# A change to a kernel

A Trainium2 kernel in raw Bass. Each change is traced through the code before it is run; then its result is given, and at the end why.

## The kernel

This version passes the check below. Parts that the changes do not touch are left out, as marked.

~~~python
from contextlib import ExitStack
from itertools import count
import numpy as np
import concourse.bass as bass
from concourse import mybir
F32 = mybir.dt.float32
BF16 = mybir.dt.bfloat16
ALU = mybir.AluOpType
ACT = mybir.ActivationFunctionType
AX = mybir.AxisListType
P = 128
BATCH, SEQ, D = 4, 1024, 128
TOKENS = BATCH * SEQ
BT = 512
TPB = BT // P
# ... lines 16 to 37 left out
    def __init__(self, engine, sem, start=0):
        self.engine, self.sem, self.start, self.n = engine, sem, start, 0
# ... lines 40 to 57 left out
        PS = ctx.enter_context(nc.psum_tensor("PS", [P, 8, BT], F32))
# ... lines 59 to 122 left out
        self.X, self.XN, self.XNT, self.IDN, self.PS, self.PW = (g[k] for k in ("X", "XN", "XNT", "IDN", "PS", "PW"))
# ... lines 124 to 297 left out
        IDN, PS, XNT = self.g["IDN"], self.g["PS"], self.g["XNT"]
# ... lines 299 to 340 left out
        PS, W = self.g["PS"], self.W
# ... lines 342 to 402 left out
        PS, h = self.g["PS"], self.HELD
# ... lines 404 to 429 left out
    IDN, PS, QQ, KK, V, O = (g[k] for k in ("IDN", "PS", "QQ", "KK", "V", "O"))
# ... lines 431 to 489 left out
    def store(engine, n, h, pairs=(0, 1)):
# ... lines 491 to 733 left out
def ffn0(nc, a, g, output, coming, next_norm):
    X, XN, XNT, IDN, PS, PW = (g[k] for k in ("X", "XN", "XNT", "IDN", "PS", "PW"))
# ... lines 736 to 738 left out
    FT = HID // P
# ... lines 740 to 1200 left out
    X, XN, XNT, IDN, PS = (g[k] for k in ("X", "XN", "XNT", "IDN", "PS"))
# ... lines 1202 to 1527 left out
class Front:
    def __init__(self, a, g, sb, sem):
        self.a, self.g = a, g
        FT = F1 // P
# ... lines 1532 to 1651 left out
        else:
            dve.wait_ge(self.s_slot, b + 1)
            if b:
                dve.wait_ge(self.s_te, b)
            ch.link(dve.tensor_tensor(self.tb[:, :, :], bc(number, [[1, MAXT], [0, E1]]),
                                      bc(self.end[0:1, :], [[0, MAXT], [1, E1]]), ALU.is_ge))
            ch.link(dve.tensor_reduce(self.tf[:, :], self.tb[:, :, :], AX.X, ALU.add))
            dve.tensor_scalar(self.te[:, b, 0:MAXT], self.tf[:, :], float(E1 - 1), None, ALU.min).then_inc(self.s_te, 1)
        self.links += ch.n
    def zero(self, pool):
        pool.memset(self.eps[:, :], LN_EPS)
        pool.memset(self.sel[:, :, :, :], 0.0).then_inc(self.s_zero, 1)
        pool.wait_ge(self.s_zero, 1)
    def rstd(self, pool, m):
        u = m % 2
        pool.wait_ge(self.s_meanvar, TPB * m + TPB)
        pool.tensor_tensor(self.ve[:, u, :], self.mv[:, u, :, 1], self.eps[:, :], ALU.add).then_inc(self.s_vareps, 1)
        pool.wait_ge(self.s_vareps, m + 1)
        if m >= 2:
            pool.wait_ge(self.s_normed, TPB * (m - 1))
        pool.tensor_tensor(self.rs[:, u, :], self.ve[:, u, :], self.g["PW"][:, :], ALU.pow).then_inc(self.s_rstd, 1)
    def send(self, pool, b, i):
        n, k = KT * b + i // 2, i % 2
        if i == 0:
            pool.wait_ge(self.s_slot, b + 1)
        pool.indirect_dma_start(self.g["GT"][b], bass.IndirectOffsetOnAxis(self.slot[:, k, n:n + 1], 0),
                                self.g["XN"][:, n, :], None).then_inc(self.s_sc[b], 16)
    def turn(self, pe, m, bank, signal):
        pe.wait_ge(self.s_normed, TPB * m + TPB)
        for j in range(TPB):
            mm = pe.transpose(self.g["PS"][:, bank, j * P:(j + 1) * P], self.g["XN"][:, TPB * m + j, :], self.g["IDN"][:, :])
        mm.then_inc(signal, 1)
    def logits(self, pe, b, bank, signal):
        if b == 0:
            pe.wait_ge(self.s_g, 16 * 4)
        pe.wait_ge(self.s_copied, HALVES * (b + 1))
        for j in range(KT):
            t = KT * b + j
            mm = pe.matmul(self.g["PS"][:, bank, j * E1:(j + 1) * E1], self.g["XNT"][:, t * P:(t + 1) * P], self.gT[:, :],
                           start=True, stop=True)
        mm.then_inc(signal, 1)
    def ranks(self, pe, b, bank, signal):
        pe.wait_ge(self.s_tri, 1)
        pe.wait_ge(self.s_sel, b + 1)
        pe.matmul(self.g["PS"][:, bank, 0:self.SEL], self.trib[:, 0, :], self.sel[:, b, :, :].rearrange("p n e -> p (n e)"),
                  start=True, stop=False, skip_group_check=True)
        for j in range(KT):
            mm = pe.matmul(self.g["PS"][:, bank, E1 * (j + 1):self.SEL], self.trib[:, 1, :],
                           bc(self.sel[:, b, j, :], [[0, KT - j], [1, E1]]), start=False, stop=(j == KT - 1), skip_group_check=True)
        mm.then_inc(signal, 1)
    def prepare(self, act):
        act.wait_ge(self.s_g, 16 * 4)
        act.activation(self.trib[:, :, :], self.tri[:, :, :], ACT.Copy).then_inc(self.s_tri, 1)
    def copy(self, act, m, bank, filled):
        act.wait_ge(*filled)
        act.activation(self.g["XNT"][:, BT * m:BT * (m + 1)], self.g["PS"][:, bank, :], ACT.Copy).then_inc(self.s_copied, 1)
    def read_logits(self, act, b, bank, filled):
        act.wait_ge(*filled)
        if b:
            act.wait_ge(self.s_d, b)
        act.activation(self.lg[:, :, :].rearrange("p n e -> p (n e)"), self.g["PS"][:, bank, 0:KT * E1], ACT.Copy).then_inc(self.s_lread, 1)
    def exps(self, act, b):
        act.wait_ge(self.s_d, b + 1)
        act.activation(self.p[:, :, :], self.p[:, :, :], ACT.Exp).then_inc(self.s_e, 1)
    def read_ranks(self, act, b, bank, filled):
        act.wait_ge(*filled)
        if b:
            act.wait_ge(self.s_slot, b)
        act.activation(self.rk[:, :, :].rearrange("p n e -> p (n e)"), self.g["PS"][:, bank, 0:self.SEL], ACT.Copy).then_inc(self.s_rread, 1)
    def read(self, kind, i):
        return {"x": (self.s_copied, i + 1), "l": (self.s_lread, i + 1), "r": (self.s_rread, i + 1)}[kind]
def ffn1(nc, a, g, front, BEGIN, filled, out=None, next_norm=None):
    X, XN, XNT, IDN, PS, GT, YT = (g[k] for k in ("X", "XN", "XNT", "IDN", "PS", "GT", "YT"))
    FT = F1 // P
    B1, W2 = front.B1, front.W2
    TILES = BATCH * MAXT
    PAIRS = TILES // 2
    CHUNKS = [4] * 7 + [2]
    NC = len(CHUNKS)
    assert sum(CHUNKS) == MAXT
# ... lines 1732 to 1738 stand in the diff
    FILL, READ, EXPS, NORM, PART = {"x": (4, 6), "l": (8,), "r": (16,)}, {"x": (5, 7), "l": (10,), "r": (18,)}, 12, 2, (
        10, 12, 13, 14, 15, 18, 19, 20, 21)
    USES = sorted((BEGIN[b] + at, b, kind, i) for b in BEGIN for kind, ats in FILL.items() for i, at in enumerate(ats)
                  if BEGIN[b] + at >= 0)
    RATE, BURST, LANDING = 1.6, 1, 2.5
    def ready(what, b):
        if what == "send":
            return BEGIN[b] + PART[-1] + 1 if b in BEGIN else 0
        return MAXT // 2 * (b + 1) + 1
    PLAN, COMBINE, at = [], {}, 0.0
    todo = {}
    for step in range(2 * KT * 6):
        if step < 2 * KT:
            what, b = "send", 2
        elif todo.get(("send", 3), 0) < 2 * KT and (at >= ready("send", 3) or todo.get(("fetch", 0), 0) == 2 * KT):
            what, b = "send", 3
        else:
            what, b = "fetch", min(b for b in range(BATCH) if todo.get(("fetch", b), 0) < 2 * KT)
        i = todo.get((what, b), 0)
        todo[what, b] = i + 1
        at = max(at, ready(what, b))
        PLAN.append((what, b, i, min(int(at if step % BURST == 0 else PLAN[-1][3]), PAIRS)))
        if what == "fetch" and i % 2 and b < BATCH - 1:
            COMBINE[int(2 * (at + LANDING))] = (b, i // 2)
        at += 1 / RATE
    assert len(COMBINE) == (BATCH - 1) * KT and len(set(PLAN)) == 2 * KT * 6
    LOADS = {3: (0,), 4: (1, 2), 5: (3, 4), 6: (5, 6, 7)}
    TURN = {HEADS[c] // 2 - 3: c for c in range(2, len(HEADS))}
    with ExitStack() as ctx:
        sb, sem = stage(nc, ctx)
        g["USES"].append("f1")
        wall, b2, wt, slot, te = front.wall, front.b2, front.wt, front.slot, front.te
        xg = sb("f1_xg", [P, NC, TPB, D])
        xT = sb("f1_xT", [P, 2, BT])
        wb = sb("f1_wb", [P, WB, W2])
        hh = sb("f1_hh", [P, UB, 2, FT, P])
        yb = sb("f1_yb", [P, YR, TPB, D])
        yk = sb("f1_yk", [P, 2, KT, 2, D])
        acc = sb("f1_acc", [P, KT, D])
        (s_tr, s_xt, s_wc, s_up, s_h, s_dn, s_ev, s_ac, s_cl, s_ad) = (sem("f1_" + n) for n in (
            "x_turned", "x_copied", "w_copied", "up_done", "hidden", "down_done", "y_ready", "combined", "clipped", "x_added"))
        s_out = sem("f1_result_stored")
# ... lines 1781 to 1786 stand in the diff
                def rows(tensors, c):
                    b = c // NC
                    first = HEADS[c] - MAXT * b
                    return tensors[b][P * first:P * (first + SIZES[c]), :].rearrange("(t p) d -> p t d", p=P)
                def load(c):
                    b, k = divmod(c, NC)
                    sp.wait_ge(front.s_sc[b], 16 * 2 * KT)
                    if b:
                        sp.wait_ge(s_tr, c - NC + 1)
                    sp.dma_start(xg[:, k, 0:SIZES[c], :], rows(GT, c)).then_inc(s_xg[k], 16)
                def store(c):
                    sp.wait_ge(s_ev, HEADS[c] + SIZES[c])
                    sp.dma_start(rows(YT, c), yb[:, c % YR, 0:SIZES[c], :]).then_inc(s_ys[c % YR], 16)
                def result(b):
                    if out is not None:
                        sp.wait_ge(s_ad, HALVES * (b + 1))
                        sp.dma_start(out[b].rearrange("(t p) d -> p t d", p=P), X[:, KT * b:KT * (b + 1), :]).then_inc(s_out, 16)
                for c in range(NC):
                    load(c)
                for b in range(BATCH):
                    for k in range(NC):
                        store(NC * b + k)
                        if b + 1 < BATCH:
                            for k2 in LOADS.get(k, ()):
                                load(NC * (b + 1) + k2)
                    if b >= 2:
                        result(b - 2)
                result(BATCH - 2)
                result(BATCH - 1)
                for r in range(YR):
                    sp.wait_ge(s_ys[r], 16 * NC * BATCH // YR)
                if out is not None:
                    sp.wait_ge(s_out, 16 * BATCH)
            @block.tensor
            def _(pe):
                def routing(k):
                    for at, (pair, b, kind, i) in enumerate(USES):
                        if pair == k:
                            if at:
                                _, b0, kind0, i0 = USES[at - 1]
                                pe.wait_ge(*front.read(kind0, HALVES * b0 + i0 if kind0 == "x" else b0))
                            if kind == "x":
                                front.turn(pe, HALVES * b + i, SPARE, front.s_turned)
                            elif kind == "l":
                                front.logits(pe, b, SPARE, front.s_l)
                            else:
                                front.ranks(pe, b, SPARE, front.s_rk)
                def turn(c):
                    b, k = divmod(c, NC)
                    pe.wait_ge(s_xg[k], 16 * (b + 1))
                    if c >= 2:
                        pe.wait_ge(s_xt, c - 1)
                    for j in range(SIZES[c]):
                        mm = pe.transpose(PS[:, c % 2, j * P:(j + 1) * P], xg[:, k, j, :], IDN[:, :])
                    mm.then_inc(s_tr, 1)
                def up(k):
                    if k >= UB:
                        pe.wait_ge(s_h, k - UB + 1)
                    for t in range(2):
                        i = 2 * k + t
                        c = CHUNK[i]
                        j = i - HEADS[c]
                        pe.wait_ge(s_xt, c + 1)
                        pe.wait_ge(s_wc, i + 1)
                        for f in range(FT):
                            mm = pe.matmul(PS[:, 2 + k % UB, (FT * t + f) * P:(FT * t + f + 1) * P],
                                           wb[:, i % WB, f * P:(f + 1) * P], xT[:, c % 2, j * P:(j + 1) * P],
                                           start=True, stop=True)
                    mm.then_inc(s_up, 1)
                def second(i, f):
                    if i == len(pe_experts):
                        b, j = divmod(i, MAXT)
                        if j == 0:
                            pe.wait_ge(front.s_te, b + 1)
                        some = pe_expert[0:min(4, MAXT - j)]
                        pe.load(some, te[0:1, b, j:j + len(some)])
                        for r in some:
                            pe_experts.append(pe.snap(r, min_val=0, max_val=E1 - 1))
                    return wall[:, bass.ds(pe_experts[i], 1), W2 + f * P:W2 + (f + 1) * P].rearrange("p e c -> p (e c)")
                pe_expert, pe_experts = [pe.alloc_register(name=f"pe_expert{k}_{len(g['USES'])}") for k in range(4)], []
                def down(k):
                    pe.wait_ge(s_h, k + 1)
                    if k >= YB:
# ... lines 1870 to 1876 stand in the diff
                turn(0)
                turn(1)
                for k in range(AHEAD):
                    up(k)
                for k in range(PAIRS):
                    if k in TURN:
                        turn(TURN[k])
                    if k + AHEAD < PAIRS:
                        up(k + AHEAD)
                    down(k)
                    routing(k)
                if next_norm:
                    for n in range(next_norm.done):
                        if n:
                            pe.wait_ge(next_norm.copied, n)
                        else:
                            pe.wait_ge(*front.read("r", BATCH - 1))
                        next_norm.turn(pe, n, SPARE)
            @block.scalar
            def _(act):
                def routing(k):
                    for b, first in BEGIN.items():
                        if k - first in READ["x"]:
                            m = HALVES * b + READ["x"].index(k - first)
                            front.copy(act, m, SPARE, (front.s_turned, m + 1 - filled["x"]))
                        elif k - first in READ["l"]:
                            front.read_logits(act, b, SPARE, (front.s_l, b + 1 - filled["l"]))
                        elif k - first == EXPS:
                            front.exps(act, b)
                        elif k - first in READ["r"]:
                            front.read_ranks(act, b, SPARE, (front.s_rk, b + 1 - filled["r"]))
                def turned(c):
                    act.wait_ge(s_tr, c + 1)
                    if c >= 2:
                        act.wait_ge(s_up, HEADS[c - 1] // 2)
                    act.activation(xT[:, c % 2, 0:P * SIZES[c]], PS[:, c % 2, 0:P * SIZES[c]], ACT.Copy).then_inc(s_xt, 1)
                turned(0)
                turned(1)
                for k in range(PAIRS):
                    act.wait_ge(s_up, k + 1)
                    if k >= UB:
                        act.wait_ge(s_dn, k - UB + 1)
                    for t in range(2):
                        for f in range(FT):
                            ins = act.activation(hh[:, k % UB, t, f, :], PS[:, 2 + k % UB, (FT * t + f) * P:(FT * t + f + 1) * P],
                                                 ACT.Gelu, bias=wb[:, (2 * k + t) % WB, B1 + f:B1 + f + 1])
                    ins.then_inc(s_h, 1)
                    routing(k)
                    if k in TURN:
                        turned(TURN[k])
                if next_norm:
                    for n in range(next_norm.done):
                        next_norm.copy(act, n, SPARE)
            @block.gpsimd
            def _(pool):
                def fetch(b, j, k):
                    n = KT * b + j
                    if (j, k) == (0, 0):
                        for r in range(YR):
                            pool.wait_ge(s_ys[r], 16 * (NC // YR) * (b + 1))
                    if b >= 2 and k == 0:
                        pool.wait_ge(s_ac, 2 * (n - 2 * KT + 1))
                    pool.indirect_dma_start(yk[:, b % 2, j, k, :], None, YT[b],
                                            bass.IndirectOffsetOnAxis(slot[:, k, n:n + 1], 0)).then_inc(s_yk[b % 2][j], 16)
                for what, b, i, pair in PLAN:
                    if (what, b, i) == ("send", 2, 0 if 2 in BEGIN else 3):
                        for m in (6, 7):
                            front.rstd(pool, m)
                    if pair:
                        pool.wait_ge(s_ev, 2 * pair)
                    if what == "send":
                        front.send(pool, b, i)
                    else:
                        fetch(b, i // 2, i % 2)
                if next_norm:
                    for n in range(next_norm.done):
                        next_norm.rstd(pool, n)
            @block.vector
            def _(dve):
                def routing(k):
                    for b, first in BEGIN.items():
                        if 0 <= k - first < HALVES:
                            front.stats(dve, HALVES * b + k - first)
                        elif NORM <= k - first < NORM + HALVES:
                            front.normalise(dve, HALVES * b + k - first - NORM)
                        elif k - first in PART:
                            front.route(dve, b, PART.index(k - first))
                def weights(i):
                    b, k = divmod(i, MAXT)
                    if k % 4 == 0:
                        if k == 0:
                            dve.wait_ge(front.s_te, b + 1)
                        some = expert[0:min(4, MAXT - k)]
                        dve.load(some, te[0:1, b, k:k + len(some)])
                        for r in some:
                            experts.append(dve.snap(r, min_val=0, max_val=E1 - 1))
                    if i >= WB:
                        dve.wait_ge(s_ev, i - WB + 1)
                    dve.tensor_copy(wb[:, i % WB, :], wall[:, bass.ds(experts[i], 1), 0:W2].rearrange("p e c -> p (e c)")
                                    ).then_inc(s_wc, 1)
                def tile_out(i):
                    c = CHUNK[i]
                    j = i - HEADS[c]
# ... lines 1980 to 1986 stand in the diff
                    dve.wait_ge(s_yk[b % 2][j], 32 * (b // 2 + 1))
                    dve.scalar_tensor_tensor(acc[:, j, :], yk[:, b % 2, j, 0, :], wt[:, 0, n:n + 1], XN[:, n, :],
                                             ALU.mult, ALU.add).then_inc(s_ac, 1)
                    dve.wait_ge(s_ac, 2 * n + 1)
                    dve.scalar_tensor_tensor(acc[:, j, :], yk[:, b % 2, j, 1, :], wt[:, 1, n:n + 1], acc[:, j, :],
                                             ALU.mult, ALU.add).then_inc(s_ac, 1)
                    if j % TPB == TPB - 1:
                        rows = slice(j - TPB + 1, j + 1)
                        xb = X[:, n - TPB + 1:n + 1, :]
                        dve.wait_ge(s_ac, 2 * n + 2)
                        dve.tensor_scalar(acc[:, rows, :], acc[:, rows, :], 100.0, -100.0, ALU.min, ALU.max).then_inc(s_cl, 1)
                        dve.wait_ge(s_cl, n // TPB + 1)
                        dve.scalar_tensor_tensor(xb, acc[:, rows, :], 0.5, xb, ALU.mult, ALU.add).then_inc(s_ad, 1)
                expert, experts = [dve.alloc_register(name=f"expert{k}_{len(g['USES'])}") for k in range(4)], []
                dve.wait_ge(front.s_w, 16 * 6)
                for i in range(WB - 2):
                    weights(i)
                for k in range(PAIRS):
                    for i in (2 * k, 2 * k + 1):
                        if i + WB - 2 < TILES:
                            weights(i + WB - 2)
                    for i in (2 * k, 2 * k + 1):
                        tile_out(i)
                    for i in (2 * k, 2 * k + 1):
                        if i in COMBINE:
                            combine(*COMBINE[i])
                    routing(k)
                for i in sorted(COMBINE):
                    if i >= TILES:
                        combine(*COMBINE[i])
                if next_norm:
                    dve.wait_ge(s_ad, next_norm.done)
                    for n in range(next_norm.done + 1):
                        if n < next_norm.done:
                            next_norm.stats(dve, n)
                        if n:
                            next_norm.normalise(dve, n - 1)
                for j in range(KT):
                    combine(BATCH - 1, j)
                dve.wait_ge(s_ad, NBLK)
def causal(nc, a, g, front, ln):
    X, XNT, IDN, PS = (g[k] for k in ("X", "XNT", "IDN", "PS"))
    ITERS = BATCH * NP
    STEPS = [(qc, kt) for qc in range(HALVES) for kt in range(TPB * (qc + 1))]
    NS = len(STEPS)
    FIRST = [STEPS.index((qc, 0)) for qc in range(HALVES)]
    SLOTS = 4
    EARLY = [("t", t, 0) for t in range(TPB)]
    LATE = [[("t", t, c) for t in range(TPB, KT)] for c in range(HALVES)]
    PREP = [("q", 0), ("k", 0)] + EARLY + [("q", 1), ("k", 1)] + LATE[0] + LATE[1] + [("m", 0), ("v", 0), ("v", 1)]
    HOOK = [[], PREP[0:2], PREP[2:4], PREP[4:8], PREP[8:10], PREP[10:12], PREP[12:14], PREP[14:]]
    assert len(HOOK) == NBLK and [use for uses in HOOK for use in uses] == PREP
    RING = [
        ([EARLY[0]], [EARLY[1]], [EARLY[2]], [("q", 1), ("z", 1)]),
        ([EARLY[3]], [], [LATE[0][0]], [("k", 1)]),
        ([LATE[0][1]], [LATE[0][2]], [LATE[0][3]], [("z", 0)]),
        ([LATE[1][0], LATE[1][1]], [LATE[1][2]], [LATE[1][3]], [("v", 0), ("m", 0), ("v", 1)]),
        ([], [("y", 1)], [], [("q", 0), ("k", 0)]),
        ([], [("y", 0)], [], []),
    ]
    GROUPS, SLOT = len(RING), range(4)
    assert 2 * GROUPS == NS and sorted(u for parts in RING for x in parts for u in x if u[0] not in "zy") == sorted(PREP)
    def target(n, use):
        if use[0] in "zy":
            return n - use[1]
        return n + 2 if use in (("q", 0), ("k", 0)) else n + 1
    HOSTED = 3
    FILL = {(2, 1): ("x", 0), (2, 4): ("x", 1), (3, 1): ("l", 0), (6, 1): ("r", 0)}
    def uses(n, pair, part):
        of = [(target(n, use), use) for use in RING[pair][part] if 0 <= target(n, use) < ITERS]
        for b in range(HOSTED):
            if part == 3 and (n - NP * (b + 1), pair) in FILL:
                kind, i = FILL[n - NP * (b + 1), pair]
                of.append((n, (kind, HALVES * b + i if kind == "x" else b)))
        return of
    AHEAD = [(1, ("q", 0)), (1, ("k", 0))]
    def banks(use):
        return 2 if use[0] in "ty" else 1
    TAIL = [(ITERS - 1, ("z", 1)), (ITERS - 1, ("y", 1))]
    NUMBER, total = {}, 0
    for of in [(0, use) for use in PREP] + AHEAD + [of for n in range(ITERS) for pair in range(GROUPS) for part in SLOT
                                                    for of in uses(n, pair, part)] + TAIL:
        NUMBER[of] = total
        total += banks(of[1])
    QKS = [of for of in NUMBER if of[1][0] in "qk"]
    CAST = {of: i + 1 for i, of in enumerate(QKS)}
    ADDS = [0]
    for i in range(ITERS * NS):
        ADDS.append(ADDS[-1] + (STEPS[i % NS] != (1, 0)))
    CUTS = [0]
    for i in range(ITERS * NS):
        qc, kt = STEPS[i % NS]
        CUTS.append(CUTS[-1] + (kt >= qc * TPB))
    with ExitStack() as ctx:
        sb, sem = stage(nc, ctx)
        w = sb("ca_w", [P, 3, NP, P])
        wo = sb("ca_wo", [P, NP, D])
        braw = sb("ca_braw", [3 * NP, P])
        bias = sb("ca_bias", [P, 3, NP])
        bo = sb("ca_bo", [P, D])
        cb = sb("ca_cb", [P, D])
        later = sb("ca_later", [P, BT])
        raw = sb("ca_raw", [P, P])
        rows = sb("ca_rows", [P, P], BF16)
        ones = sb("ca_ones", [P, HD])
        Q = sb("ca_q", [P, 2, SEQ])
# ... lines 2093 to 2098 left out
        S = sb("ca_s", [P, HALVES, 2, BT])
# ... lines 2100 to 2121 left out
        for (_, use), num in NUMBER.items():
# ... lines 2123 to 2560 left out
~~~

## The check

Each version is built for the chip and then run in the instruction-level simulator with its race detector on. The run must end, and the outputs must be finite and agree with the reference within bounds. A version can fail by a data race, a semaphore race, a deadlock, NaN or inf, wrong values, a read of memory that it has not written, or a refusal by the build. The simulator fills memory that was never written with NaN and refuses most reads of bytes that still belong to an earlier tile.

## Change 1, to the kernel above

~~~diff
--- before.py
+++ after.py
@@ -1732,7 +1732,7 @@
     HEADS = [MAXT * b + sum(CHUNKS[:c]) for b in range(BATCH) for c in range(NC)]
     SIZES = CHUNKS * BATCH
     CHUNK = [c for c, size in enumerate(SIZES) for _ in range(size)]
-    UB, YB, WB, YR = 3, 2, 8, 4
+    UB, YB, WB, YR = 3, 4, 16, 4
     AHEAD = 2
     SPARE = 7
     assert BATCH == 4
@@ -1781,6 +1781,9 @@
         s_xg = [sem(f"f1_x_loaded{c}") for c in range(NC)]
         s_ys = [sem(f"f1_y_stored{r}") for r in range(YR)]
         s_yk = [[sem(f"f1_y_back{u}_{j}") for j in range(KT)] for u in range(2)]
+        def result_of(i):
+            at = i % (2 * YB)
+            return PS[:, 5 + at // TPB, at % TPB * D:(at % TPB + 1) * D]
         with nc.Block() as block:
             @block.sync
             def _(sp):
@@ -1870,7 +1873,7 @@
                         pe.wait_ge(s_ev, 2 * (k - YB + 1))
                     for t in range(2):
                         for f in range(FT):
-                            mm = pe.matmul(PS[:, 5 + k % YB, t * D:(t + 1) * D], hh[:, k % UB, t, f, :],
+                            mm = pe.matmul(result_of(2 * k + t), hh[:, k % UB, t, f, :],
                                            second(2 * k + t, f),
                                            start=(f == 0), stop=(f == FT - 1))
                     mm.then_inc(s_dn, 1)
@@ -1980,7 +1983,7 @@
                     if j == 0 and c >= YR:
                         dve.wait_ge(s_ys[c % YR], 16 * (c // YR))
                     dve.wait_ge(s_dn, i // 2 + 1)
-                    dve.tensor_tensor(yb[:, c % YR, j, :], PS[:, 5 + i // 2 % YB, i % 2 * D:(i % 2 + 1) * D],
+                    dve.tensor_tensor(yb[:, c % YR, j, :], result_of(i),
                                       b2[:, bass.ds(experts[i], 1), :].rearrange("p e c -> p (e c)"), ALU.add).then_inc(s_ev, 1)
                 def combine(b, j):
                     n = KT * b + j
~~~

### Trace

1. The hunks in order.
 - Constants: `YB` 2 to 4 and `WB` 8 to 16. These touch `wb`, its slots and lookahead, the `down` throttle on `s_ev`, and the `weights` throttle.
 - New `result_of(i)`: a PSUM view, bank `5 + at // TPB`, column `at % TPB * D`, with `at = i % 8`.
 - `down` writes `result_of(2 * k + t)` in place of bank `5 + k % YB`.
 - `tile_out` reads `result_of(i)`.

2. Addresses. `TPB = 512 // 128 = 4` and `D = 128`. Tiles 0, 1, 2, 3 lie in bank 5 at columns 0, 128, 256, 384; tiles 4 to 7 lie in bank 6. Tile 8 returns to bank 5, column 0. The last, 119, has at = 7: bank 6, columns 384 to 511. No view crosses a bank, and bank 7 (`SPARE`) stays free. Writer and reader use the same function, so names and bytes agree.

3. Are the bytes of a slot safe when reused? `down(4)` waits `pe.wait_ge(s_ev, 2 * (k - YB + 1))`, value 2: tiles 0 and 1 are evacuated, the very slots it rewrites. At k = 30 the value is 54, covering tiles 52 and 53, the slots of 60 and 61. At k = 59 it is 112, covering 110 and 111. Column reuse closes.

4. Does `start=(f == 0)` harm a neighbouring group in the bank? It clears the bank's bits, not its data. One tile's FT matmuls finish issuing before the next tile starts, so no open group is cut. The sums stay right.

5. Is bank use ordered between engines? Before, pair k had bank 5 + k % 2 alone, and its next writer `down(k + 2)` waited `s_ev >= 2 * (k + 1)`. Now pairs 0 and 1 share bank 5.
 - PE: `down(0)` increments `s_dn` to 1. Next come `routing(0)`, `up(3)` (waiting `s_h >= 1`, already needed by `down(0)`), and `down(1)`, which waits only `s_h >= 2`, since k < 4.
 - DVE: `tile_out(0)` waits `s_dn >= 1`, then reads bank 5, columns 0 to 127, on all partitions.
 - ACT needs `s_up >= 2` to raise `s_h` to 2; `up(1)` ran in the prologue. Nothing in that chain waits for `s_ev` of tiles 0 or 1.
 So the writes of `down(1)` to bank 5, columns 256 to 511, and the reads of `tile_out(0)` and `tile_out(1)` are unordered.

6. Does a later throttle order it? `down(5)` writes bank 5 after `s_ev >= 4`, which covers tiles 0 to 3; pair 4, tiles 8 and 9, sits in the same bank and is read from `s_dn >= 5`. The reads of pair 4 and the writes of `down(5)` are again unordered, as for every even k with its successor. The `weights` path does not help: at k = 4 it needs `up` matmuls behind copies of tiles far later, not behind this read. The Trainium skill's PSUM page states that two engines on one bank and quadrant collide even at disjoint columns, that the hardware does not arbitrate, and that guarding goes by bank, not by address. All four quadrants are shared here. This is a bank conflict.

7. Does `WB = 16` break the weight ring? The prologue fills tiles 0 to 13. In iteration k, `weights(2k + 15)` waits `s_ev >= 2k`; earlier `tile_out` calls give exactly 2k. Reaching `s_ev = i - 15` implies the down matmul and hence the Gelu of tile i - 16, the last reader of that slot. The ring closes.

8. Can the earlier expert load hang on `s_te`? Batch 3 starts at tile 90, now requested at k = 38 instead of 42. `BEGIN` is not printed. If batch 3 is hosted, its partition ends at BEGIN + 21; its sends begin at pair BEGIN + 22 or later and end about 9 pairs on. They must land before `turn(24)` at k = 42, so the passing code requires BEGIN[3] of about 11 or less, finishing by k = 32. For batch 2, `turn(16)` at k = 27 gives BEGIN[2] of about -4, finishing by 17, before k = 23. No hang follows.

9. Registers and space. `experts[i]` is a snapped value and already outlived the four-register reload; more are now live at once, and any limit is not shown. `wb` grows by 8 × `W2` elements; `W2`, the dtype and the remaining space are left out, so no total can be formed.

10. Weighing. Slot reuse, accumulation and the weight ring hold. The unordered write and read of one bank starts with pairs 0 and 1 and recurs for each even pair. An allocation refusal is possible but unsupported by the printed lines. The expected failure is a PSUM bank conflict between `down(1)` and `tile_out(0)`.

Verdict before the run: it fails with a data race (chance of passing: 17 in 100).

### Result

The version failed with a data race.

~~~text
PsumBankConflict: PSUM bank conflict (core 0): DVE READ(PS) and the earlier PE WRITE(PS) both use PSUM bank 5, partitions 0-31, and nothing orders them: the earlier instruction is PE instruction #8270 and engine DVE is only synchronized with PE instructions through #8258.
Prior Instruction I-27717 :  PE Matmult out=[dt.float32@PS_set+2944:[[4096, 128], [1, 128]]] in=[dt.float32@f1_wall_11_set:R[PE_tmp_27715][[7196, 128], [1, 128]], dt.float32@f1_hh_13_set+896:[[1536, 128], [1, 128]]] start_tensor_calc=False stop_tensor_calc=True tile_size=(128, 128) tile_position=(0, 0)  update:S[f1_down_done_13]++1
Current Instruction I-31798 : DVE TensorTensor out=[dt.float32@f1_yb_13_set:[[2048, 128], [1, 128]]] in=[dt.float32@PS_set+2560:[[4096, 128], [1, 128]], dt.float32@f1_b2_11_set:R[DVE_tmp_31803][[1792, 128], [1, 128]]] op=AluOpType.add  update:S[f1_y_ready_13]++1
~~~

## Trying a fix

Step 5 found this: `tile_out(0)` reads bank 5 (PS+2560) unordered with `down(1)`, the write at PS+2944, PE #8270; DVE is synchronized only through #8258. A repair must hand over whole banks both ways: read after both pairs, rewrite after all four tiles, as step 6's recurrence needs.

~~~diff
--- before.py
+++ after.py
@@ -1871,5 +1871,5 @@
                     pe.wait_ge(s_h, k + 1)
                     if k >= YB:
-                        pe.wait_ge(s_ev, 2 * (k - YB + 1))
+                        pe.wait_ge(s_ev, TPB * (k // 2 - 1))
                     for t in range(2):
                         for f in range(FT):
@@ -1983,5 +1983,5 @@
                     if j == 0 and c >= YR:
                         dve.wait_ge(s_ys[c % YR], 16 * (c // YR))
-                    dve.wait_ge(s_dn, i // 2 + 1)
+                    dve.wait_ge(s_dn, 2 * (i // TPB) + 2)
                     dve.tensor_tensor(yb[:, c % YR, j, :], result_of(i),
                                       b2[:, bass.ds(experts[i], 1), :].rearrange("p e c -> p (e c)"), ALU.add).then_inc(s_ev, 1)
~~~

Tiles 0 to 3 are read at `s_dn >= 2`; `down(4)` rewrites their bank at `s_ev >= 4`. With 60 pairs the last group ends at 60, so no count is unreachable. `up(k + 3)` needs weights through tile 2k + 7, already copied. The new risk is a cycle: DVE at even k now waits for `down(k + 1)`, so `routing(k)` on PE or ACT must not need DVE's `routing(k)`. The left-out `route` likely raises `s_d` before `EXPS`. Passing is more likely. Chance of passing: 77 in 100.

The patched version passed the check.

The run confirms that both waits together pass; neither was tested alone, and the patched version was not run on a chip. The patch cures the fault and keeps `YB` 4 and `WB` 16. It gives up overlap of an even pair's reads with the next `down`. "as step 6's recurrence needs" fits only the read wait; the rewrite wait orders `down(4)` after the reads of tiles 2 and 3. The try's "must" is too strong for the read side: a wait in `down(k + 1)`, at even k, for the reads of pair k would order the same accesses. The forecast's `s_d` order was a guess at left-out lines.

## Why change 1 failed

The rule comes from the message and from the Trainium skill's PSUM page: two engines on one bank and quadrant must be ordered, even at disjoint columns. Before the change each pair had a whole bank, so the wait that freed its slots also freed its bank, and `s_dn` marked the bank's last write before the reads.

On a chip, an actual overlap raises `PSUM_COLLISION` and can return wrong data; no chip was run.

The trace in hindsight. Step 5 decided it and named the reported pair. Its "Next come `routing(0)`, `up(3)`" is incomplete as a list: `HEADS[2] // 2 - 3` is 1, so `turn(2)` precedes `up(3)`; it waits on `s_xg`, and on `s_xt`, not on `s_ev`, so the finding stands.

Step 6 lists only even pairs with their successors. The reuse side was open too: `down(4)` waited `s_ev >= 2`, which does not cover the reads of tiles 2 and 3 in bank 5. Whether a wait in `routing` happened to order them depends on `BEGIN`, which is not printed.

Steps 8 and 9 rested on left-out values, `BEGIN`, `W2` and the space total. The failing version was built and reached the simulator, so its space and registers were accepted. The patched version keeps `WB` 16 and `weights` before `tile_out`, and it ran to the end, so the hang considered in step 8 does not occur in it.

To carry over. When PSUM results of successive steps are packed into one bank, check the order both ways: the reuse wait must cover every outstanding read by another engine in that bank and quadrant, and every write there must be ordered before or after each such read, not only the writes to the columns that are read.
